# A change to a kernel

A Trainium2 kernel in raw Bass. Each change is traced through the code before it is run; then its result is given, and at the end why.

## The inputs

The reference program's inputs, by name, type and shape:

~~~text
L0_attn_hidden_states: float32 [4, 256, 512]
L0_attn_Wq: float32 [512, 4096]
L0_attn_bq: float32 [4096]
L0_attn_Wk: float32 [512, 4096]
L0_attn_bk: float32 [4096]
L0_attn_Wv: float32 [512, 4096]
L0_attn_bv: float32 [4096]
L0_attn_Wo: float32 [4096, 512]
L0_attn_bo: float32 [512]
L0_attn_gq: float32 [4096]
L0_attn_gk: float32 [4096]
L0_ffn_lora_A: float32 [8, 16, 512]
L0_ffn_lora_B: float32 [8, 512, 16]
L0_ffn_W: float32 [512, 512]
L0_ffn_bias: float32 [512]
L0_ffn_lora_weights: float32 [8]
L0_c: float32 [4, 512]
L0_wmod: float32 [512, 3072]
~~~

## The kernel

This version passes the check below. Parts that the changes do not touch are left out, as marked.

~~~python
import concourse.bass as bass
from concourse import mybir
from concourse.alu_op_type import AluOpType as ALU
from contextlib import ExitStack
F32 = mybir.dt.float32
F32R = mybir.dt.float32r
ACT = mybir.ActivationFunctionType
AX = mybir.AxisListType
B, S, D = 4, 256, 512
H, HD = 32, 128
INNER = H * HD
T = B * S
P = 128
KT = D // P
NT = T // P
QT = S // P
HALF = T // 2
NG = H // 2
UNITS = 2 * B
NU = NG * UNITS
LN_EPS, RMS_EPS = 1e-5, 1e-6
SOFTMAX_SCALE = HD ** -0.5
NR, RANK = 8, 16
LORA_SCALE = 2.0
PARTS = ((0, 0), (0, 1), (1, 0))
SA, CA, GA, SB, CB, GB = range(6)
LAST_PAIR_BEFORE = {4: (1, 2)}
LAST_PAIR_AFTER = {3: (0,), 4: (3, 4)}
def after(eng, sem, n):
    if isinstance(n, int) and n <= 0:
        return
    eng.wait_ge(sem, n)
def loop_peeled(eng, n, body):
    body(0)
    with eng.Fori(1, n - 1) as i:
        body(i)
    body(n - 1)
def adaln_block(nc, x, wq, bq, wk, bk, wv, bv, wo, bo, gq, gk, lora_a, lora_b, w_ffn, b_ffn,
                lora_w, c, wmod, out):
    ctx = ExitStack()
    with ctx:
        def sb(name, shape, dt=F32):
            return ctx.enter_context(nc.sbuf_tensor(name, shape, dt))
        def sem(name):
            return ctx.enter_context(nc.semaphore(name))
        qk_dram = nc.dram_tensor("qk_spill", [H, 2, P, T], F32, kind="Internal").ap()
        gate_dram = nc.dram_tensor("gate_rows", [2, B, D], F32, kind="Internal").ap()
        hT = [sb("hT_hi", [P, KT, T], F32R), sb("hT_lo", [P, KT, T], F32R)]
# ... lines 49 to 59 left out
        rk = sb("rk", [P, T])
        wstage = sb("wstage", [P, 4096])
        ident = sb("ident", [P, P])
        ones = sb("ones", [P, P])
# ... lines 64 to 69 left out
        mod1 = sb("mod1", [P, 2, KT, B])
# ... lines 71 to 74 left out
        rms = sb("rms", [P, 4, 2 * NT])
        qscale = sb("qscale", [P, 2, NT])
        rowmax = sb("rowmax", [P, 2, QT])
        negmax = sb("negmax", [P, 2, QT])
        rowsum = sb("rowsum", [P, 2, QT])
        rowinv = sb("rowinv", [P, 2, QT])
        lora_coef = sb("lora_coef", [P, 2])
        gate_row = sb("gate_row", [B, 2, D])
        gate_sign = sb("gate_sign", [B, 2, D])
        mod_row = gate_sign[:, :, :]
        w_raw = wstage[:, 0:2048].rearrange("p (j w k n) -> p j w k n", j=2, w=2, k=KT)
        ws = [t[:, :, :, 0:D].rearrange("p j w (k n) -> p j w k n", k=KT) for t in qks]
        square = attn[:, 0:4, :]
        sumsq = attn[:, 4:8, :]
        x_sb = qk_raw[:, :, :, :].rearrange("p j w t -> p (j w t)").rearrange("p (n d) -> p n d", n=NT)
        wmod_a = attn[:, :, :].rearrange("p n d -> p (n d)").rearrange("p (k m) -> p k m", k=KT)
        wmod_b = wstage[:, :].rearrange("p (k m) -> p k m", k=KT)
        h_tmp = [prob[:, n, :, :].rearrange("p q s -> p (q s)") for n in range(2)] + [
            rk[:, n * HALF:(n + 1) * HALF] for n in range(2)]
# ... lines 94 to 103 left out
        bank = [ctx.enter_context(nc.psum_tensor(f"bank{i}", [P, 512], F32)) for i in range(8)]
# ... lines 105 to 109 left out
        small_in, mod1_in, mod2_in = sem("small_in"), [sem(f"mod1_in{k}") for k in range(KT)], sem("mod2_in")
# ... lines 111 to 117 left out
        mod_row_mm, mod_row_ready = sem("mod_row_mm"), sem("mod_row_ready")
        mod_mm, mod_ready = sem("mod_mm"), sem("mod_ready")
        xn_ready, hT_mm, h_affine, hT_hi_ready, hT_lo_ready = (
            sem("xn_ready"), sem("hT_mm"), sem("h_affine"), sem("hT_hi_ready"), sem("hT_lo_ready"))
        w_in = [sem("w_in0"), sem("w_in1")]
        w_hi, w_lo = sem("w_hi"), sem("w_lo")
        proj_mm, squared, summed, scaled = sem("proj_mm"), sem("squared"), sem("summed"), sem("scaled")
        spilled = [sem("spilled0"), sem("spilled1")]
        rms_mm, rms_var, rms_root, rms_cols = sem("rms_mm"), sem("rms_var"), sem("rms_root"), sem("rms_cols")
        rk_mm, rk_ready = sem("rk_mm"), sem("rk_ready")
# ... lines 128 to 154 left out
        def at(ap, i):
            if isinstance(i, int):
                return ap[i]
            return ap[bass.ds(i, 1)].rearrange("o ... -> (o ...)") if len(ap.shape) == 1 else drop(ap[bass.ds(i, 1)])
        def drop(ap):
            names = "abcdefg"[:len(ap.shape) - 1]
            return ap.rearrange(f"o {' '.join(names)} -> (o {names[0]}) {' '.join(names[1:])}")
# ... lines 162 to 168 left out
            def load_w(h, j):
                for w in range(2):
                    sp.dma_start(w_raw[:, j, w], at(w_t[w], h)).then_inc(w_in[j], 16)
            for j in range(2):
                load_w(j, j)
            def load_qk(g, j):
                for w in (1, 0):
                    sp.dma_start(qk_raw[:, j, w, :], at(qk_dram, 2 * g + j)[w]).then_inc(qk_in[j], 16)
            def pair_a(g):
                for j in range(2):
                    h = 2 * g + j
                    if not (isinstance(g, int) and g == NG - 1):
                        after(sp, w_lo, 2 * h + 2)
                        load_w(h + 2, j)
                    if isinstance(g, int) and h == H - 1:
                        after(sp, spilled[0], 32 * NG)
                        load_qk(0, 0)
                    for w in range(2):
                        after(sp, scaled, 4 * h + 2 * w + 2)
                        sp.dma_start(at(qk_dram, h)[w], qk_raw[:, j, w, :]).then_inc(spilled[j], 16)
# ... lines 189 to 195 left out
            def pair_b(g):
                last = isinstance(g, int) and g == NG - 1
                if not last:
                    for j in range(2):
                        after(sp, qk_lo, 2 * (2 * g + j) + 2)
                        load_qk(g + 1, j)
                if isinstance(g, int) and g == 0:
                    after(sp, mod_ready, 4)
                    for i, m in enumerate((GA, GB)):
                        sp.dma_start(wmod_b[:, :, i * D:(i + 1) * D], wmod_t[:, :, m * D:(m + 1) * D]).then_inc(gate_w_in, 16)
                if last:
                    after(sp, gate_ready, 2)
                    sp.dma_start(gate_dram.rearrange("g b d -> b g d"), gate_row[:, :, :]).then_inc(gate_stored, 16)
                    sp.wait_ge(gate_stored, 16)
                    for m in range(2):
                        sp.dma_start(gates[:, m], gate_dram[m].rearrange("(a b) d -> a b d", a=1).to_broadcast([P, B, D])).then_inc(gate_in, 16)
# ... lines 212 to 215 left out
            def load_x(t):
                sp.dma_start(x_sb[:, t:t + 2, :], x_tiles[:, t:t + 2, :]).then_inc(x_again[t // 2], 16)
# ... lines 218 to 240 left out
        def _(pool):
# ... lines 242 to 248 left out
            def pair_a(g):
                for j in range(2):
                    h = 2 * g + j
                    for s in range(4):
                        after(pool, squared, 4 * h + s + 1)
                        after(pool, summed, 4 * h - 4 + s + 1)
                        if isinstance(g, int) and h == 0:
                            nc.gpsimd.tensor_copy(sumsq[:, s], square[:, s]).then_inc(summed, 1)
                        else:
                            nc.gpsimd.tensor_tensor(sumsq[:, s], sumsq[:, s], square[:, s], ALU.add).then_inc(summed, 1)
            def split_lo(dst, raw, hi, done):
                nc.gpsimd.tensor_tensor(dst, raw, hi.bitcast(F32), ALU.subtract).then_inc(done, 1)
            def norm_k(g, j):
                after(pool, qk_in[j], 32 * (g + 1))
                nc.gpsimd.tensor_tensor(qk_raw[:, j, 1, :], qk_raw[:, j, 1, :], rk[:, :], ALU.mult).then_inc(k_normed, 1)
            def lo_qk(g, j, parts=(0, 1)):
                for w in parts:
                    after(pool, qk_hi, 2 * (2 * g + j) + w + 1)
                    split_lo(qks[1][:, j, w, :], qk_raw[:, j, w, :], qks[0][:, j, w, :], qk_lo)
            def lo_wv(g):
                after(pool, wv_hi, g + 1)
                split_lo(wvs[1][:, :, :], wv_raw[:, :, :], wvs[0][:, :, :], wv_lo)
            def lo_wo(g):
                after(pool, wo_hi, g + 1)
                split_lo(wos[1][:, :, :], wo_raw[:, :, :], wos[0][:, :, :], wo_lo)
            lo_wv(0)
            loop_peeled(pool, NG, pair_a)
            lo_qk(0, 0, (0,))
            pool.wait_ge(k_normed, 1)
            norm_k(0, 1)
            pool.wait_ge(qk_lo, 2)
            lo_qk(0, 1)
            def pair_b(g):
                last = isinstance(g, int) and g == NG - 1
                if not last:
                    after(pool, wv_lo, g + 1)
                    pool.dma_start(wv_raw[:, :, :], at(wv_t, g + 1)).then_inc(wv_in, 16)
                    norm_k(g + 1, 0)
                    lo_wv(g + 1)
                    lo_qk(g + 1, 0)
                if last:
                    pool.wait_ge(lora_hi, 1)
                    split_lo(lora_as[1], lora_a_raw, lora_as[0], lora_lo)
                    pool.wait_ge(gate_in, 32)
                    for t in range(6):
                        x_and_attn(t)
                lo_wo(g)
                if not last:
                    after(pool, wo_lo, g + 1)
                    pool.dma_start(wo_raw[:, :, :], at(wo_t, g + 1)).then_inc(wo_in, 16)
                    norm_k(g + 1, 1)
                    lo_qk(g + 1, 1)
            def x_and_attn(t):
                pool.wait_ge(attn_added, 8 * (NG - 2) + t + 1)
                nc.gpsimd.tensor_tensor(attn[:, t], attn[:, t], gates[:, 0, t // QT], ALU.mult).then_inc(attn_gated, 1)
                pool.wait_ge(attn_gated, t + 1)
                pool.wait_ge(x_again[t // 2], 16)
                nc.gpsimd.tensor_tensor(attn[:, t], attn[:, t], x_sb[:, t, :], ALU.add).then_inc(x_under, 1)
# ... lines 307 to 309 left out
            def add_last(b):
                for t in (2 * b, 2 * b + 1):
                    pool.wait_ge(last_gated, t + 1)
                    nc.gpsimd.tensor_tensor(x_sb[:, t], x_sb[:, t], attn[:, t], ALU.add).then_inc(x_done, 1)
# ... lines 314 to 317 left out
            for b in range(B):
                after(pool, x_biased, 2 * b - 2)
                nc.gpsimd.tensor_tensor(gb_bias[:, b % 2], gates[:, 1, b], bias_bc, ALU.mult).then_inc(bias_gated, 1)
                pool.wait_ge(bias_gated, b + 1)
                for t in (2 * b, 2 * b + 1):
                    pool.wait_ge(xn2, t + 1)
                    nc.gpsimd.tensor_tensor(x_sb[:, t], x_sb[:, t], gb_bias[:, b % 2], ALU.add).then_inc(x_biased, 1)
                if b >= 1:
                    for t in (2 * b - 2, 2 * b - 1):
                        pool.wait_ge(x_biased, t + 1)
                        pool.wait_ge(out_gated, t + 1)
                        nc.gpsimd.tensor_tensor(attn[:, t], attn[:, t], x_sb[:, t], ALU.add).then_inc(out_ready, 1)
        @block.scalar
        def _(act):
# ... lines 332 to 336 left out
            act.wait_ge(cT_mm, 1)
            nc.scalar.activation(silu[:, 1, :], bank[0][:, 0:KT * B], ACT.Exp, scale=-1.0).then_inc(c_exp, 1)
            for half in range(2):
                act.wait_ge(stat_ready, half + 1)
                nc.scalar.activation(norm[:, 1, 4 * half:4 * half + 4], norm[:, 0, 4 * half:4 * half + 4], ACT.Sqrt).then_inc(root_ready, 1)
            def copy_mod_row(n, ps):
                act.wait_ge(mod_row_mm, n + 1)
                nc.scalar.activation(mod_row[:, n % 2, :], ps[0:B, :], ACT.Copy).then_inc(mod_row_ready, 1)
            for m in range(2):
                copy_mod_row(m, bank[5 + m])
            for n in range(2 * KT):
                half, k = divmod(n, KT)
                act.wait_ge(hT_mm, n + 1)
                if n == 0:
                    act.wait_ge(mod_ready, 2)
                if n >= 4:
                    act.wait_ge(hT_lo_ready, n - 3)
                for i in range(2):
                    b = 2 * half + i
                    nc.scalar.activation(h_tmp[n % 4][:, i * S:(i + 1) * S], bank[n][:, i * S:(i + 1) * S], ACT.Identity,
                                         scale=mod1[:, 1, k, b:b + 1], bias=mod1[:, 0, k, b:b + 1]).then_inc(h_affine, 1)
            def pair_a(g):
                for j in range(2):
                    h = 2 * g + j
                    for s in range(4):
                        w = s // 2
                        after(act, proj_mm, 4 * h + s + 1)
                        after(act, summed, 4 * h - 4 + s + 1)
                        if s == 0:
                            after(act, vec_now_a, h + 1)
                        nc.scalar.activation(square[:, s], bank[4 * j + s][:, :], ACT.Square,
                                             bias=vec_now[:, j, w:w + 1]).then_inc(squared, 1)
            def hi_copy(dst, src, done):
                nc.scalar.activation(dst, src, ACT.Copy).then_inc(done, 1)
            def hi_wv(g):
                after(act, wv_in, 16 * (g + 1))
                after(act, v_mm, 8 * g)
                hi_copy(wvs[0][:, :, :], wv_raw[:, :, :], wv_hi)
            def hi_wo(g):
                after(act, wo_in, 16 * (g + 1))
                after(act, wo_mm, 8 * g)
                hi_copy(wos[0][:, :, :], wo_raw[:, :, :], wo_hi)
            def hi_qk(g, j, w):
                h = 2 * g + j
                if w:
                    after(act, k_normed, h + 1)
                else:
                    after(act, qk_in[j], 32 * (g + 1))
                after(act, score_mm, 4 * (h - 1))
                if isinstance(g, int) and g == 0:
                    act.wait_ge(proj_mm, 4 * (H - 1 + j))
                hi_copy(qks[0][:, j, w, :], qk_raw[:, j, w, :], qk_hi)
            def hi_v(n, s):
                after(act, v_mm, n + 1)
                hi_copy(v[0][:, s, :], aux_bank[s % 2][:, 0:2 * HD], v_hi)
            def exp(g, u, i):
                b = i % B
                after(act, negmax_done, u + 1)
                after(act, pT_mm, u - 1)
                for q in range(QT):
                    t = QT * b + q
                    nc.scalar.activation(prob[:, i % 2, q, :], s_bank[i % 2][:, q * S:(q + 1) * S], ACT.Exp,
                                         scale=qscale[:, 0, t:t + 1], bias=negmax[:, i % 2, q:q + 1],
                                         accum_out=rowsum[:, i % 2, q:q + 1]).then_inc(exp_done, 1)
            def hi_pT(u, i):
                after(act, pT_mm, u + 1)
                after(act, o_mm, u - 1)
                hi_copy(pT[0][:, i % 2, :, :], pT_bank[i % 2][:, :].rearrange("p (k q) -> p k q", k=QT), pT_hi)
            def hi_o(u, i, h):
                j, b = divmod(i, B)
                after(act, o_mm, u + 1)
                if b == 0:
                    after(act, vec_now_b, h + 1)
                nc.scalar.activation(oT[0][:, j, b * S:(b + 1) * S], o_bank[i % 2][:, 0:S], ACT.Identity,
                                     bias=vec_now[:, j, 4:5]).then_inc(o_hi, 1)
            def root(b):
                act.wait_ge(var2, b + 1)
                nc.scalar.activation(norm[:, 1, 2 * b:2 * b + 2], norm[:, 0, 2 * b:2 * b + 2], ACT.Sqrt).then_inc(root2, 1)
            def apply_norm(b):
                act.wait_ge(norm2_ready, b + 1)
                for t in (2 * b, 2 * b + 1):
                    nc.scalar.activation(attn[:, t, :], x_sb[:, t, :], ACT.Identity, scale=norm[:, 2, t:t + 1],
                                         bias=norm[:, 3, t:t + 1]).then_inc(xn2, 1)
            hi_wv(0)
            loop_peeled(act, NG, pair_a)
            hi_qk(0, 0, 0)
            for s in range(2):
                hi_v(s, s)
            act.wait_ge(rms_var, 1)
            nc.scalar.activation(rms[:, 1, :], rms[:, 0, :], ACT.Sqrt).then_inc(rms_root, 1)
            for s in range(2, 4):
                hi_v(s, s)
            hi_qk(0, 0, 1)
            for s in range(4, NT):
                hi_v(s, s)
            hi_qk(0, 1, 0)
            hi_qk(0, 1, 1)
            exp(0, 0, 0)
            exp(0, 1, 1)
            hi_pT(0, 0)
            exp(0, 2, 2)
            def pair_b(g):
                first, last = isinstance(g, int) and g == 0, isinstance(g, int) and g == NG - 1
                for i in range(UNITS):
                    u = UNITS * g + i
                    if not (last and i + 1 >= UNITS):
                        hi_pT(u + 1, (i + 1) % UNITS)
                    if i == 0 and not last:
                        hi_wv(g + 1)
                    if i in (1, 2) and not last:
                        hi_qk(g + 1, 0, i - 1)
                    if i == 4:
                        hi_wo(g)
                    if i in (5, 6) and not last:
                        hi_qk(g + 1, 1, i - 5)
                    if not (last and i + 3 >= UNITS):
                        exp(g, u + 3, (i + 3) % UNITS)
                    hi_o(u, i, 2 * g + i // B)
                    if first and i < 2:
                        copy_mod_row(2 + i, aux_bank[i])
                    if i >= B and not last:
                        for t in range(2):
                            s = 2 * (i - B) + t
                            hi_v(8 * (g + 1) + s, s)
                    if last:
                        if i == 0:
                            act.wait_ge(lora_in, 16 * (1 + NR))
                            act.wait_ge(v_mm, 8 * NG)
                            hi_copy(lora_as[0], lora_a_raw, lora_hi)
                        for n in LAST_PAIR_BEFORE.get(i, ()) + LAST_PAIR_AFTER.get(i, ()):
                            hi_ffn(n)
                        if i > B + 1:
                            root(i - B - 2)
                        if i == UNITS - 1:
                            apply_norm(0)
            def hi_ffn(n):
                act.wait_ge(ffn_mm, n + 1)
                if n == 0:
                    act.wait_ge(coef_ready, 1)
                    nc.scalar.activation(bT[0], aux_bank[0][:, :], ACT.Copy, scale=lora_coef[:, 1:2]).then_inc(ffn_hi, 1)
                else:
                    hi_copy(ffnT[0][:, n - 1, :], aux_bank[n % 2][:, :], ffn_hi)
# ... lines 479 to 502 left out
        def _(dve):
            steps = [0]
            def link(ins):
                steps[0] += 1
                ins.then_inc(dve_step, 1)
                dve.wait_ge(dve_step, steps[0])
            def newton(y, var, tmp):
                link(nc.vector.tensor_tensor(tmp, y, y, ALU.mult))
                link(nc.vector.tensor_tensor(tmp, tmp, var, ALU.mult))
                link(nc.vector.tensor_scalar(tmp, tmp, -0.5, 1.5, ALU.mult, ALU.add))
                return nc.vector.tensor_tensor(y, y, tmp, ALU.mult)
# ... lines 514 to 519 left out
            def modulation(dst, ps, n):
                cols = ps[:, 0:2 * KT * B].rearrange("p (m k b) -> p m k b", m=2, k=KT)
                dve.wait_ge(mod_mm, n + 1)
                nc.vector.tensor_copy(dst[:, 0], cols[:, 0]).then_inc(mod_ready, 1)
                nc.vector.tensor_scalar(dst[:, 1], cols[:, 1], 1.0, None, ALU.add).then_inc(mod_ready, 1)
# ... lines 525 to 541 left out
            for half in range(2):
                start_norm(half)
            def split_w(g, j):
                h = 2 * g + j
                after(dve, w_in[j], 32 * (g + 1))
                after(dve, proj_mm, 4 * (h - 1))
                for w in range(2):
                    nc.vector.tensor_copy(ws[0][:, j, w], w_raw[:, j, w]).then_inc(w_hi, 1)
                for w in range(2):
                    after(dve, w_hi, 2 * h + w + 1)
                    nc.vector.tensor_tensor(ws[1][:, j, w], w_raw[:, j, w], ws[0][:, j, w].bitcast(F32),
                                            ALU.subtract).then_inc(w_lo, 1)
            def take_vectors(h, j, done):
                src = vec[:, :, h:h + 1] if isinstance(h, int) else vec[:, :, bass.ds(h, 1)]
                nc.vector.tensor_scalar(vec_now[:, j, :], src.rearrange("p a o -> p (a o)"), 1.0, None, ALU.mult).then_inc(done, 1)
            dve.wait_ge(small_in, 96)
            nc.vector.tensor_scalar(lora_coef[:, 1:2], lora_coef[:, 0:1], LORA_SCALE, None, ALU.mult).then_inc(coef_ready, 1)
            dve.wait_ge(vec_mm, 1)
            nc.vector.tensor_copy(vec[:, :, :], bank[4][:, 0:5 * H].rearrange("p (a h) -> p a h", a=5)).then_inc(vec_ready, 1)
            modulation(mod1, bank[7], 0)
            split_w(0, 0)
            dve.wait_ge(vec_ready, 1)
            for n in range(2 * KT):
                half, k = divmod(n, KT)
                dve.wait_ge(h_affine, 2 * n + 2)
                hi = hT[0][:, k, half * HALF:(half + 1) * HALF]
                nc.vector.tensor_copy(hi, h_tmp[n % 4]).then_inc(hT_hi_ready, 1)
                dve.wait_ge(hT_hi_ready, n + 1)
                nc.vector.tensor_tensor(hT[1][:, k, half * HALF:(half + 1) * HALF], h_tmp[n % 4], hi.bitcast(F32),
                                        ALU.subtract).then_inc(hT_lo_ready, 1)
            def pair_a(g):
                for j in range(2):
                    h = 2 * g + j
                    if j == 0:
                        split_w(g, 1)
                    elif not (isinstance(g, int) and g == NG - 1):
                        split_w(g + 1, 0)
                    after(dve, squared, 4 * (h - 1))
                    take_vectors(h, j, vec_now_a)
                    after(dve, spilled[j], 32 * g)
                    after(dve, vec_now_a, h + 1)
                    for s in range(4):
                        w, half = divmod(s, 2)
                        after(dve, squared, 4 * h + s + 1)
                        nc.vector.tensor_scalar(qk_raw[:, j, w, half * HALF:(half + 1) * HALF], bank[4 * j + s][:, :],
                                                vec_now[:, j, w:w + 1], vec_now[:, j, 2 + w:3 + w],
                                                ALU.add, ALU.mult).then_inc(scaled, 1)
            loop_peeled(dve, NG, pair_a)
            def lo_v(n, s):
                after(dve, v_hi, n + 1)
                nc.vector.tensor_tensor(v[1][:, s, :], aux_bank[s % 2][:, 0:2 * HD], v[0][:, s, :].bitcast(F32),
                                        ALU.subtract).then_inc(v_lo, 1)
            for s in range(2):
                lo_v(s, s)
            dve.wait_ge(rms_mm, 1)
            nc.vector.tensor_scalar(rms[:, 0, :], bank[2][:, 0:2 * NT], 1.0 / INNER, RMS_EPS, ALU.mult, ALU.add).then_inc(rms_var, 1)
            dve.wait_ge(rms_root, 1)
            link(nc.vector.reciprocal(rms[:, 2, :], rms[:, 1, :]))
            newton(rms[:, 2, :], rms[:, 0, :], rms[:, 3, :]).then_inc(rms_cols, 1)
            dve.wait_ge(rms_cols, 1)
            nc.vector.tensor_scalar(qscale[:, 0, :], rms[:, 2, 0:NT], SOFTMAX_SCALE, None, ALU.mult)
            nc.vector.tensor_scalar(qscale[:, 1, :], rms[:, 2, 0:NT], -SOFTMAX_SCALE, None, ALU.mult)
            for s in range(2, 4):
                lo_v(s, s)
            dve.wait_ge(rk_mm, 1)
            for i in range(2):
                nc.vector.tensor_copy(rk[:, i * HALF:(i + 1) * HALF], bank[i][:, :]).then_inc(rk_ready, 1)
            dve.wait_ge(qk_in[0], 32)
            dve.wait_ge(rk_ready, 2)
            nc.vector.tensor_tensor(qk_raw[:, 0, 1, :], qk_raw[:, 0, 1, :], rk[:, :], ALU.mult).then_inc(k_normed, 1)
            for s in range(4, 6):
                lo_v(s, s)
            dve.wait_ge(qk_hi, 2)
            nc.vector.tensor_tensor(qks[1][:, 0, 1, :], qk_raw[:, 0, 1, :], qks[0][:, 0, 1, :].bitcast(F32),
                                    ALU.subtract).then_inc(qk_lo, 1)
            for s in range(6, NT):
                lo_v(s, s)
            def maxima(u, i):
                b = i % B
                after(dve, score_mm, u + 1)
                nc.vector.tensor_reduce(rowmax[:, i % 2, :], s_bank[i % 2][:, :].rearrange("p (q s) -> p q s", q=QT),
                                        AX.X, ALU.max).then_inc(max_done, 1)
                after(dve, max_done, u + 1)
                nc.vector.tensor_tensor(negmax[:, i % 2, :], rowmax[:, i % 2, :], qscale[:, 1, QT * b:QT * (b + 1)],
                                        ALU.mult).then_inc(negmax_done, 1)
            def normalise(u, i):
                after(dve, exp_done, QT * (u + 1))
                nc.vector.reciprocal(rowinv[:, i % 2, :], rowsum[:, i % 2, :]).then_inc(inv_done, 1)
                after(dve, inv_done, u + 1)
                for q in range(QT):
                    last = nc.vector.tensor_scalar(prob[:, i % 2, q, :], prob[:, i % 2, q, :], rowinv[:, i % 2, q:q + 1],
                                                   None, ALU.mult)
                last.then_inc(prob_ready, 1)
            def lo_pT(u, i):
                after(dve, pT_hi, u + 1)
                nc.vector.tensor_tensor(pT[1][:, i % 2, :, :], pT_bank[i % 2][:, :].rearrange("p (k q) -> p k q", k=QT),
                                        pT[0][:, i % 2, :, :].bitcast(F32), ALU.subtract).then_inc(pT_lo, 1)
            def lo_o(u, i, h):
                j, b = divmod(i, B)
                after(dve, o_hi, u + 1)
                after(dve, vec_now_b, h + 1)
                nc.vector.scalar_tensor_tensor(out=oT[1][:, j, b * S:(b + 1) * S], in0=o_bank[i % 2][:, 0:S],
                                               scalar=vec_now[:, j, 4:5], in1=oT[0][:, j, b * S:(b + 1) * S].bitcast(F32),
                                               op0=ALU.add, op1=ALU.subtract).then_inc(o_lo, 1)
            def add_attn(g, t):
                after(dve, wo_mm, 8 * g + t + 1)
                nc.vector.tensor_tensor(attn[:, t, :], aux_bank[t % 2][:, :], attn[:, t, :], ALU.add).then_inc(attn_added, 1)
            def residual(b, before_stats=lambda: None):
                two = (2 * b, 2 * b + 1)
                for t in two:
                    dve.wait_ge(wo_mm, 8 * (NG - 1) + t + 1)
                    dve.wait_ge(x_under, t + 1)
                    nc.vector.tensor_tensor(x_sb[:, t, :], aux_bank[t % 2][:, :], gates[:, 0, b, :], ALU.mult).then_inc(last_gated, 1)
                if b == B - 1:
                    for t in two:
                        dve.wait_ge(last_gated, t + 1)
                        nc.vector.tensor_tensor(x_sb[:, t, :], x_sb[:, t, :], attn[:, t, :], ALU.add).then_inc(last_x_done, 1)
                before_stats()
                for t in two:
# ... lines 661 to 670 left out
            def norm_factors(b):
                two = slice(2 * b, 2 * b + 2)
                dve.wait_ge(root2, b + 1)
                link(nc.vector.reciprocal(norm[:, 2, two], norm[:, 1, two]))
                link(newton(norm[:, 2, two], norm[:, 0, two], norm[:, 3, two]))
                nc.vector.scalar_tensor_tensor(out=norm[:, 3, two], in0=mv[:, two, 0], scalar=-1.0, in1=norm[:, 2, two],
                                               op0=ALU.mult, op1=ALU.mult).then_inc(norm2_ready, 1)
            maxima(0, 0)
            maxima(1, 1)
            normalise(0, 0)
            normalise(1, 1)
            lo_pT(0, 0)
            maxima(2, 2)
            normalise(2, 2)
            def pair_b(g):
                first, last = isinstance(g, int) and g == 0, isinstance(g, int) and g == NG - 1
                for i in range(UNITS):
                    u = UNITS * g + i
                    if not (last and i + 1 >= UNITS):
                        lo_pT(u + 1, (i + 1) % UNITS)
                    if not (last and i + 3 >= UNITS):
                        maxima(u + 3, (i + 3) % UNITS)
                    if i < B and not first:
                        for t in (2 * i, 2 * i + 1):
                            add_attn(g - 1, t)
                    if not (last and i + 3 >= UNITS):
                        normalise(u + 3, (i + 3) % UNITS)
                    if i % B == 0:
                        after(dve, o_hi, UNITS * (g - 1) + i + B)
                        take_vectors(2 * g + i // B, i // B, vec_now_b)
                    lo_o(u, i, 2 * g + i // B)
                    if i >= B and not last:
                        for s in (2 * (i - B), 2 * (i - B) + 1):
                            lo_v(8 * (g + 1) + s, s)
                    if first and i == B - 1:
                        modulation(mod2, aux_bank[0], 1)
                        dve.wait_ge(bo_in, 16)
                    if first and i == UNITS - 1:
                        clamp_gates()
                    if last:
                        for n in LAST_PAIR_BEFORE.get(i, ()) + LAST_PAIR_AFTER.get(i, ()):
                            lo_ffn(n)
                        if i > B:
                            residual(i - B - 1, before_stats=lambda: norm_factors(i - B - 2) if i > B + 1 else None)
# ... lines 715 to 740 left out
            def finish(b):
                for t in (2 * b, 2 * b + 1):
                    dve.wait_ge(out_mm, t + 1)
                    nc.vector.tensor_tensor(attn[:, t, :], bank[4 + t % 2][:, :], gates[:, 1, b, :], ALU.mult).then_inc(out_gated, 1)
                    if t >= 6:
                        dve.wait_ge(out_gated, t + 1)
                        dve.wait_ge(x_biased, t + 1)
                        nc.vector.tensor_tensor(attn[:, t, :], attn[:, t, :], x_sb[:, t, :], ALU.add).then_inc(out_ready_last, 1)
            lo_h2(0)
            norm_factors(2)
# ... lines 751 to 760 left out
        def _(pe):
            mm = nc.tensor.matmul
            def product(out_, lhs, rhs, steps):
                n = len(steps) * len(PARTS)
                for i, (k, (a, b)) in enumerate([(k, p) for k in steps for p in PARTS]):
                    last = mm(out_, lhs(a, k), rhs(b, k), start=i == 0, stop=i == n - 1)
                return last
            pe.wait_ge(ident_ready, 2)
            pe.wait_ge(c_in, 16)
            for k in range(KT):
                last = nc.tensor.transpose(bank[0][:, k * B:(k + 1) * B], c_row[:, k * P:(k + 1) * P], ident[0:B, 0:B])
            last.then_inc(cT_mm, 1)
            def mod_rows(ps, w, m, ready=()):
                for k in range(KT):
                    if ready:
                        pe.wait_ge(ready[k], 16)
                    last = mm(ps[0:B, :], cT[:, k, :], w[:, k, m * D:(m + 1) * D], start=k == 0, stop=k == KT - 1)
                return last
            def mod_columns(ps):
                for m in range(2):
                    for k in range(KT):
                        n = m * KT + k
                        last = nc.tensor.transpose(ps[:, n * B:(n + 1) * B], mod_row[:, m, k * P:(k + 1) * P], ident[0:B, 0:B])
                return last
            def x_transposes(n):
                half, k = divmod(n, KT)
                pe.wait_ge(xn_ready, 4 * half + 4)
                for t in range(4):
                    last = nc.tensor.transpose(bank[n][:, t * P:(t + 1) * P], x_sb[:, 4 * half + t, k * P:(k + 1) * P], ident[:])
                last.then_inc(hT_mm, 1)
            pe.wait_ge(cT_ready, 1)
            for n in range(KT):
                x_transposes(n)
            pe.wait_ge(small_in, 96)
            for i in range(5):
                last = nc.tensor.transpose(bank[4][:, i * H:(i + 1) * H], vec_rows[:, i, :], ident[0:H, 0:H])
            last.then_inc(vec_mm, 1)
            for m in range(2):
                mod_rows(bank[5 + m], wmod_a, m, mod1_in).then_inc(mod_row_mm, 1)
            pe.wait_ge(mod_row_ready, 2)
            mod_columns(bank[7]).then_inc(mod_mm, 1)
            pe.wait_ge(vec_ready, 1)
            for n in range(KT, 2 * KT):
                if n == 2 * KT - 1:
                    pe.wait_ge(mod_ready, 2)
                x_transposes(n)
            def pair_a(g):
                for j in range(2):
                    h = 2 * g + j
                    for w in range(2):
                        after(pe, w_lo, 2 * h + w + 1)
                        after(pe, scaled, 4 * (h - 2) + 2 * w + 2)
                        steps = [(k, i, half) for k in range(KT) for i in range(len(PARTS)) for half in range(2)]
                        if isinstance(g, int) and h == 0:
                            steps.sort(key=lambda step: step[2])
                        for k, i, half in steps:
                            a, b = PARTS[i]
                            if isinstance(g, int) and h == 0 and w == 0:
                                pe.wait_ge(hT_lo_ready, KT * half + k + 1)
                            done = k == KT - 1 and i == len(PARTS) - 1
                            last = mm(bank[4 * j + 2 * w + half][:, :], ws[a][:, j, w, k, :],
                                      hT[b][:, k, half * HALF:(half + 1) * HALF],
                                      start=k == 0 and i == 0, stop=done)
                            if done:
                                last.then_inc(proj_mm, 1)
            loop_peeled(pe, NG, pair_a)
            def values(g, s):
                n = 8 * g + s
                after(pe, wv_lo, g + 1)
                if s == 0 and isinstance(g, int) and g == 1:
                    pe.wait_ge(mod_ready, 4)
                if s < 2 and isinstance(g, int) and g == 0:
                    pe.wait_ge(scaled, 4 * H)
                elif s >= 2 or (isinstance(g, int) and g == 1):
                    after(pe, v_lo, n - 1)
                else:
                    after(pe, attn_added, 8 * (g - 2) + 6 + s + 1)
                product(aux_bank[s % 2][:, 0:2 * HD], lambda a, k: hT[a][:, k, s * P:(s + 1) * P],
                        lambda b, k: wvs[b][:, k, :], range(KT)).then_inc(v_mm, 1)
            for s in range(2):
                values(0, s)
            for t in range(2 * NT):
                if t % 4 == 0:
                    pe.wait_ge(summed, 4 * (H - 1) + t // 4 + 1)
                last = mm(bank[2][:, t:t + 1], sumsq[:, t // 4, (t % 4) * P:(t % 4 + 1) * P], ones[:, 0:1], start=True, stop=True)
            last.then_inc(rms_mm, 1)
            for s in range(2, 4):
                values(0, s)
            pe.wait_ge(rms_cols, 1)
            for t in range(NT):
                last = mm(bank[t // 4][:, (t % 4) * P:(t % 4 + 1) * P], rms[:, 2, NT + t:NT + t + 1].to_broadcast([P, P]),
                          ident[:], start=True, stop=True)
            last.then_inc(rk_mm, 1)
            for s in range(4, NT):
                values(0, s)
            def scores(g, u, i):
                j, b = divmod(i, B)
                if b == 0:
                    after(pe, qk_lo, 2 * (2 * g + j) + 2)
                for q in range(QT):
                    rows = slice(b * S + q * P, b * S + (q + 1) * P)
                    last = product(s_bank[i % 2][:, q * S:(q + 1) * S], lambda a, _: qks[a][:, j, 0, rows],
                                   lambda a, _: qks[a][:, j, 1, b * S:(b + 1) * S], [0])
                last.then_inc(score_mm, 1)
            def transposes(u, i):
                after(pe, prob_ready, u + 1)
                after(pe, pT_lo, u - 1)
                for k in range(QT):
                    for q in range(QT):
                        last = nc.tensor.transpose(pT_bank[i % 2][:, k * S + q * P:k * S + (q + 1) * P],
                                                   prob[:, i % 2, q, k * P:(k + 1) * P], ident[:])
                last.then_inc(pT_mm, 1)
            def weigh(g, u, i):
                j, b = divmod(i, B)
                after(pe, pT_lo, u + 1)
                after(pe, v_lo, 8 * g + 2 * b + 2)
                after(pe, o_lo, u - 1)
                product(o_bank[i % 2][:, 0:S], lambda a, k: v[a][:, 2 * b + k, j * HD:(j + 1) * HD],
                        lambda a, k: pT[a][:, i % 2, k, :], range(QT)).then_inc(o_mm, 1)
            def project(g, t):
                after(pe, wo_lo, g + 1)
# ... lines 882 to 892 left out
                product(aux_bank[t % 2][:, :], lambda a, j: oT[a][:, j, t * P:(t + 1) * P],
                        lambda a, j: wos[a][:, j, :], range(2)).then_inc(wo_mm, 1)
            def ffn_weights(n):
                ps = aux_bank[n % 2]
# ... lines 897 to 914 left out
            def gate_rows():
                pe.wait_ge(gate_w_in, 32)
                for m in range(2):
                    pe.wait_ge(v_lo, 16 + m - 1)
                    mod_rows(aux_bank[m], wmod_b, m).then_inc(gate_mm, 1)
            pe.wait_ge(rk_ready, 2)
            scores(0, 0, 0)
            scores(0, 1, 1)
            transposes(0, 0)
            scores(0, 2, 2)
            def pair_b(g):
                first, last = isinstance(g, int) and g == 0, isinstance(g, int) and g == NG - 1
                for i in range(UNITS):
                    u = UNITS * g + i
                    if not (last and i + 1 >= UNITS):
                        transposes(u + 1, (i + 1) % UNITS)
                    if not (last and i + 3 >= UNITS):
                        scores(g + (i + 3) // UNITS, u + 3, (i + 3) % UNITS)
                    if i < B and not first:
                        for t in (2 * i, 2 * i + 1):
                            project(g - 1, t)
                    if last:
                        for n in LAST_PAIR_BEFORE.get(i, ()):
                            ffn_weights(n)
                    if i < B and first:
                        if i < 2:
                            pe.wait_ge(mod2_in, 16)
                            pe.wait_ge(v_lo, 8)
                            mod_rows(aux_bank[i], wmod_b, i).then_inc(mod_row_mm, 1)
                        elif i == 2:
                            pe.wait_ge(mod_row_ready, 4)
                            mod_columns(aux_bank[0]).then_inc(mod_mm, 1)
                    weigh(g, u, i)
                    if last:
                        for n in LAST_PAIR_AFTER.get(i, ()):
                            ffn_weights(n)
                    if i >= B and not last:
                        for s in (2 * (i - B), 2 * (i - B) + 1):
                            values(g + 1, s)
                    if first and i == UNITS - 1:
                        gate_rows()
                    if i > B and last:
                        for t in (2 * (i - B - 1), 2 * (i - B - 1) + 1):
                            project(g, t)
# ... lines 959 to 984 left out
_INS = ["L0_attn_hidden_states", "L0_attn_Wq", "L0_attn_bq", "L0_attn_Wk", "L0_attn_bk", "L0_attn_Wv", "L0_attn_bv",
        "L0_attn_Wo", "L0_attn_bo", "L0_attn_gq", "L0_attn_gk", "L0_ffn_lora_A", "L0_ffn_lora_B", "L0_ffn_W",
        "L0_ffn_bias", "L0_ffn_lora_weights", "L0_c", "L0_wmod"]
def kernel(**inputs):
# ... lines 989 to 993 left out
    for name in _INS:
        a = np.ascontiguousarray(inputs[name])
        arrays[f"in_{name}"] = a
        args.append(nc.dram_tensor(f"in_{name}", a.shape, mybir.dt.from_np(a.dtype), kind="ExternalInput").ap())
    args.append(nc.dram_tensor("out_x", (B, S, D), F32, kind="ExternalOutput").ap())
# ... lines 999 to 1002 left out
~~~

## The check

Each version is built for the chip and then run in the instruction-level simulator with its race detector on. The run must end, and the outputs must be finite and agree with the reference within bounds. A version can fail by a data race, a semaphore race, a deadlock, NaN or inf, wrong values, a read of memory that it has not written, or a refusal by the build. The simulator fills memory that was never written with NaN and refuses most reads of bytes that still belong to an earlier tile.

## Change 1, to the kernel above

~~~diff
--- before.py
+++ after.py
@@ -78,6 +78,7 @@
         negmax = sb("negmax", [P, 2, QT])
         rowsum = sb("rowsum", [P, 2, QT])
         rowinv = sb("rowinv", [P, 2, QT])
+        exp_table = sb("exp_table", [P, 1])
         lora_coef = sb("lora_coef", [P, 2])
         gate_row = sb("gate_row", [B, 2, D])
         gate_sign = sb("gate_sign", [B, 2, D])
@@ -271,6 +272,11 @@
             def lo_wo(g):
                 after(pool, wo_hi, g + 1)
                 split_lo(wos[1][:, :, :], wo_raw[:, :, :], wos[0][:, :, :], wo_lo)
+            pool.wait_ge(w_in[0], 32)
+            for w in range(2):
+                nc.gpsimd.tensor_copy(ws[0][:, 0, w], w_raw[:, 0, w]).then_inc(w_hi, 1)
+                pool.wait_ge(w_hi, w + 1)
+                split_lo(ws[1][:, 0, w], w_raw[:, 0, w], ws[0][:, 0, w], w_lo)
             lo_wv(0)
             loop_peeled(pool, NG, pair_a)
             lo_qk(0, 0, (0,))
@@ -340,10 +346,9 @@
                 act.wait_ge(stat_ready, half + 1)
                 nc.scalar.activation(norm[:, 1, 4 * half:4 * half + 4], norm[:, 0, 4 * half:4 * half + 4], ACT.Sqrt).then_inc(root_ready, 1)
             def copy_mod_row(n, ps):
-                act.wait_ge(mod_row_mm, n + 1)
+                act.wait_ge(mod_row_mm, max(n, 1))
                 nc.scalar.activation(mod_row[:, n % 2, :], ps[0:B, :], ACT.Copy).then_inc(mod_row_ready, 1)
-            for m in range(2):
-                copy_mod_row(m, bank[5 + m])
+            copy_mod_row(0, bank[5])
             for n in range(2 * KT):
                 half, k = divmod(n, KT)
                 act.wait_ge(hT_mm, n + 1)
@@ -360,7 +365,10 @@
                     h = 2 * g + j
                     for s in range(4):
                         w = s // 2
-                        after(act, proj_mm, 4 * h + s + 1)
+                        if isinstance(g, int) and h == 0:
+                            act.wait_ge(proj_mm, 4)
+                        else:
+                            after(act, proj_mm, 4 * h + s + 1)
                         after(act, summed, 4 * h - 4 + s + 1)
                         if s == 0:
                             after(act, vec_now_a, h + 1)
@@ -424,17 +432,22 @@
                 hi_v(s, s)
             act.wait_ge(rms_var, 1)
             nc.scalar.activation(rms[:, 1, :], rms[:, 0, :], ACT.Sqrt).then_inc(rms_root, 1)
-            for s in range(2, 4):
-                hi_v(s, s)
+            nc.scalar.activation(exp_table[:, :], ones[:, 0:1], ACT.Exp)
+            hi_v(2, 2)
+            act.wait_ge(rk_mm, 1)
+            nc.scalar.activation(rk[:, HALF:T], bank[1][:, :], ACT.Copy).then_inc(rk_ready, 1)
+            hi_v(3, 3)
             hi_qk(0, 0, 1)
-            for s in range(4, NT):
-                hi_v(s, s)
+            hi_v(4, 4)
+            exp(0, 0, 0)
+            hi_v(5, 5)
+            exp(0, 1, 1)
             hi_qk(0, 1, 0)
+            hi_v(6, 6)
+            hi_pT(0, 0)
             hi_qk(0, 1, 1)
-            exp(0, 0, 0)
-            exp(0, 1, 1)
-            hi_pT(0, 0)
             exp(0, 2, 2)
+            hi_v(7, 7)
             def pair_b(g):
                 first, last = isinstance(g, int) and g == 0, isinstance(g, int) and g == NG - 1
                 for i in range(UNITS):
@@ -556,10 +569,11 @@
                 nc.vector.tensor_scalar(vec_now[:, j, :], src.rearrange("p a o -> p (a o)"), 1.0, None, ALU.mult).then_inc(done, 1)
             dve.wait_ge(small_in, 96)
             nc.vector.tensor_scalar(lora_coef[:, 1:2], lora_coef[:, 0:1], LORA_SCALE, None, ALU.mult).then_inc(coef_ready, 1)
+            dve.wait_ge(mod_row_mm, 1)
+            nc.vector.tensor_copy(mod_row[:, 1, :], bank[6][0:B, :]).then_inc(mod_row_ready, 1)
             dve.wait_ge(vec_mm, 1)
             nc.vector.tensor_copy(vec[:, :, :], bank[4][:, 0:5 * H].rearrange("p (a h) -> p a h", a=5)).then_inc(vec_ready, 1)
             modulation(mod1, bank[7], 0)
-            split_w(0, 0)
             dve.wait_ge(vec_ready, 1)
             for n in range(2 * KT):
                 half, k = divmod(n, KT)
@@ -573,6 +587,8 @@
                 for j in range(2):
                     h = 2 * g + j
                     if j == 0:
+                        if isinstance(g, int) and g == 0:
+                            dve.wait_ge(w_lo, 2)
                         split_w(g, 1)
                     elif not (isinstance(g, int) and g == NG - 1):
                         split_w(g + 1, 0)
@@ -601,21 +617,17 @@
             dve.wait_ge(rms_cols, 1)
             nc.vector.tensor_scalar(qscale[:, 0, :], rms[:, 2, 0:NT], SOFTMAX_SCALE, None, ALU.mult)
             nc.vector.tensor_scalar(qscale[:, 1, :], rms[:, 2, 0:NT], -SOFTMAX_SCALE, None, ALU.mult)
-            for s in range(2, 4):
-                lo_v(s, s)
+            lo_v(2, 2)
             dve.wait_ge(rk_mm, 1)
-            for i in range(2):
-                nc.vector.tensor_copy(rk[:, i * HALF:(i + 1) * HALF], bank[i][:, :]).then_inc(rk_ready, 1)
+            nc.vector.tensor_copy(rk[:, 0:HALF], bank[0][:, :]).then_inc(rk_ready, 1)
             dve.wait_ge(qk_in[0], 32)
             dve.wait_ge(rk_ready, 2)
             nc.vector.tensor_tensor(qk_raw[:, 0, 1, :], qk_raw[:, 0, 1, :], rk[:, :], ALU.mult).then_inc(k_normed, 1)
-            for s in range(4, 6):
-                lo_v(s, s)
+            lo_v(3, 3)
             dve.wait_ge(qk_hi, 2)
             nc.vector.tensor_tensor(qks[1][:, 0, 1, :], qk_raw[:, 0, 1, :], qks[0][:, 0, 1, :].bitcast(F32),
                                     ALU.subtract).then_inc(qk_lo, 1)
-            for s in range(6, NT):
-                lo_v(s, s)
+            lo_v(4, 4)
             def maxima(u, i):
                 b = i % B
                 after(dve, score_mm, u + 1)
@@ -678,10 +690,13 @@
             maxima(0, 0)
             maxima(1, 1)
             normalise(0, 0)
+            lo_v(5, 5)
             normalise(1, 1)
+            lo_v(6, 6)
             lo_pT(0, 0)
             maxima(2, 2)
             normalise(2, 2)
+            lo_v(7, 7)
             def pair_b(g):
                 first, last = isinstance(g, int) and g == 0, isinstance(g, int) and g == NG - 1
                 for i in range(UNITS):
@@ -770,10 +785,8 @@
             for k in range(KT):
                 last = nc.tensor.transpose(bank[0][:, k * B:(k + 1) * B], c_row[:, k * P:(k + 1) * P], ident[0:B, 0:B])
             last.then_inc(cT_mm, 1)
-            def mod_rows(ps, w, m, ready=()):
-                for k in range(KT):
-                    if ready:
-                        pe.wait_ge(ready[k], 16)
+            def mod_rows(ps, w, m, tiles=range(KT)):
+                for k in tiles:
                     last = mm(ps[0:B, :], cT[:, k, :], w[:, k, m * D:(m + 1) * D], start=k == 0, stop=k == KT - 1)
                 return last
             def mod_columns(ps):
@@ -789,14 +802,18 @@
                     last = nc.tensor.transpose(bank[n][:, t * P:(t + 1) * P], x_sb[:, 4 * half + t, k * P:(k + 1) * P], ident[:])
                 last.then_inc(hT_mm, 1)
             pe.wait_ge(cT_ready, 1)
-            for n in range(KT):
-                x_transposes(n)
+            for k in range(KT):
+                if k == KT // 2:
+                    for n in range(KT):
+                        x_transposes(n)
+                pe.wait_ge(mod1_in[k], 16)
+                for m in range(2):
+                    last = mod_rows(bank[5 + m], wmod_a, m, (k,))
+            last.then_inc(mod_row_mm, 1)
             pe.wait_ge(small_in, 96)
             for i in range(5):
                 last = nc.tensor.transpose(bank[4][:, i * H:(i + 1) * H], vec_rows[:, i, :], ident[0:H, 0:H])
             last.then_inc(vec_mm, 1)
-            for m in range(2):
-                mod_rows(bank[5 + m], wmod_a, m, mod1_in).then_inc(mod_row_mm, 1)
             pe.wait_ge(mod_row_ready, 2)
             mod_columns(bank[7]).then_inc(mod_mm, 1)
             pe.wait_ge(vec_ready, 1)
@@ -804,25 +821,35 @@
                 if n == 2 * KT - 1:
                     pe.wait_ge(mod_ready, 2)
                 x_transposes(n)
+            def project_qk(j, w, k, i, half):
+                a, b = PARTS[i]
+                first, done = k == 0 and i == 0, k == KT - 1 and i == len(PARTS) - 1
+                ins = mm(bank[4 * j + 2 * w + half][:, :], ws[a][:, j, w, k, :],
+                         hT[b][:, k, half * HALF:(half + 1) * HALF], start=first, stop=done)
+                if done:
+                    ins.then_inc(proj_mm, 1)
+            def first_head():
+                for half in range(2):
+                    for k in range(KT):
+                        for w in range(2):
+                            if half == 0 and k == 0:
+                                pe.wait_ge(w_lo, w + 1)
+                            pe.wait_ge(hT_lo_ready, KT * half + k + 1)
+                            for i in range(len(PARTS)):
+                                project_qk(0, w, k, i, half)
             def pair_a(g):
                 for j in range(2):
                     h = 2 * g + j
+                    if isinstance(g, int) and h == 0:
+                        first_head()
+                        continue
                     for w in range(2):
                         after(pe, w_lo, 2 * h + w + 1)
                         after(pe, scaled, 4 * (h - 2) + 2 * w + 2)
-                        steps = [(k, i, half) for k in range(KT) for i in range(len(PARTS)) for half in range(2)]
-                        if isinstance(g, int) and h == 0:
-                            steps.sort(key=lambda step: step[2])
-                        for k, i, half in steps:
-                            a, b = PARTS[i]
-                            if isinstance(g, int) and h == 0 and w == 0:
-                                pe.wait_ge(hT_lo_ready, KT * half + k + 1)
-                            done = k == KT - 1 and i == len(PARTS) - 1
-                            last = mm(bank[4 * j + 2 * w + half][:, :], ws[a][:, j, w, k, :],
-                                      hT[b][:, k, half * HALF:(half + 1) * HALF],
-                                      start=k == 0 and i == 0, stop=done)
-                            if done:
-                                last.then_inc(proj_mm, 1)
+                        for k in range(KT):
+                            for i in range(len(PARTS)):
+                                for half in range(2):
+                                    project_qk(j, w, k, i, half)
             loop_peeled(pe, NG, pair_a)
             def values(g, s):
                 n = 8 * g + s
@@ -844,14 +871,13 @@
                     pe.wait_ge(summed, 4 * (H - 1) + t // 4 + 1)
                 last = mm(bank[2][:, t:t + 1], sumsq[:, t // 4, (t % 4) * P:(t % 4 + 1) * P], ones[:, 0:1], start=True, stop=True)
             last.then_inc(rms_mm, 1)
-            for s in range(2, 4):
-                values(0, s)
+            values(0, 2)
             pe.wait_ge(rms_cols, 1)
             for t in range(NT):
                 last = mm(bank[t // 4][:, (t % 4) * P:(t % 4 + 1) * P], rms[:, 2, NT + t:NT + t + 1].to_broadcast([P, P]),
                           ident[:], start=True, stop=True)
             last.then_inc(rk_mm, 1)
-            for s in range(4, NT):
+            for s in range(3, 5):
                 values(0, s)
             def scores(g, u, i):
                 j, b = divmod(i, B)
@@ -920,8 +946,11 @@
             pe.wait_ge(rk_ready, 2)
             scores(0, 0, 0)
             scores(0, 1, 1)
+            for s in range(5, 7):
+                values(0, s)
             transposes(0, 0)
             scores(0, 2, 2)
+            values(0, 7)
             def pair_b(g):
                 first, last = isinstance(g, int) and g == 0, isinstance(g, int) and g == NG - 1
                 for i in range(UNITS):
~~~

### Trace

1. The hunks in order.
   - New SBUF tile `exp_table` [P,1].
   - Pool gains the split of head 0's weights (`w_in[0]`, `w_hi`, `w_lo`, `ws`).
   - `copy_mod_row` waits `max(n, 1)`; ACT copies only `bank[5]`.
   - ACT's head 0 squares wait `proj_mm` 4.
   - ACT's start of phase b is reordered, with a dummy Exp and a copy of half of `rk` from `bank[1]`.
   - DVE copies `bank[6]` to `mod_row[:, 1]`, loses `split_w(0, 0)`, and waits `w_lo` 2 before `split_w(0, 1)`.
   - DVE's `lo_v` calls and `rk` copy are reordered.
   - PE interleaves the modulation rows over banks 5 and 6, with one `mod_row_mm` increment.
   - PE gets `first_head`, in order half, k, w over banks 0 to 3.
   - PE's `values` calls are spread among the scores.

2. Pool's weight split. `pool.wait_ge(w_in[0], 32)` covers both DMAs of `load_w(0, 0)`. The next increments of that semaphore come from `load_w(2, 0)`, behind `w_lo` 2. Pool raises `w_hi` to 1 and waits 1, subtracts (`w_lo` 1), then raises `w_hi` to 2 and waits 2 (`w_lo` 2). Could DVE's `w_hi` increments satisfy a Pool wait? DVE makes its first one in `split_w(0, 1)`, behind `dve.wait_ge(w_lo, 2)`, so no. DVE then waits 3 and 4, as `2 * h + w + 1` with h=1 gives. All operands are SBUF, legal for Pool. Whether a left-out line aliases another early buffer onto `qks` cannot be read here.

3. Modulation rows. `mod_row_mm` reaches 1 at the last matmul (k=3, m=1). The Trainium skill's TensorE page says matmuls complete in program order, so bank 5 is complete too. Banks 5 and 6 accumulate separately, and a `start` clears only its own bank. Later increments give 2 and 3 in `pair_b(0)`, and `copy_mod_row(2)` and `copy_mod_row(3)` wait 2 and 3. `mod_row_ready` gets one increment from ACT and one from DVE; PE waits 2, which needs both. Later values are 3 and 4, with a wait at 4. The counts agree.

4. Is there a cycle at the start? PE: `mod_row_mm`, vector transposes, `vec_mm`, then `mod_row_ready` 2. DVE needs `mod_row_mm` 1, then `vec_mm` 1, and its `mod_row_ready` increment precedes the second. `mod_mm` follows for `modulation`, after DVE raised `vec_ready`. Printed lines contain no cycle. `x_transposes(5)` and `(6)` reuse banks 5 and 6 after `mod_row_ready` 2; `(4)` after `vec_ready`; `(7)` after `mod_ready` 2. These reuses are ordered.

5. `first_head`, by hand. `x_transposes(n)` writes `bank[n]`, so banks 0 to 3 hold the transposed x of half 0, k=0..3. ACT reads `bank[n]` in its affine loop: `h_tmp[n % 4]...bank[n]...then_inc(h_affine, 1)`. DVE then makes hi and lo: `dve.wait_ge(h_affine, 2 * n + 2)`, ending with `hT_lo_ready` at n+1. `project_qk` writes `bank[4 * j + 2 * w + half]`.
   - half 0, k=0, w=0: waits `w_lo` 1 and `hT_lo_ready` 1, writes bank 0. ACT's n=0 read is closed.
   - half 0, k=0, w=1: waits `w_lo` 2 and `hT_lo_ready` 1, writes bank 2 with `start=True`.
   - half 0, k=2: the first wait of 3 on `hT_lo_ready`, too late for that first write.
   - half 1, k=0: `hT_lo_ready` 5, writes banks 1 and 3, whose reads (n=1, n=3) are closed by then.

6. Is ACT's read of bank 2 (n=2) ordered before PE's write for w=1? `hT_lo_ready` 1 requires `h_affine` 2, which ACT posts after its two n=0 activations; n=2's posts are 5 and 6. DVE may post lo 1 while ACT is still at n=1 or n=2.

7. Could another wait cover it? PE's preceding waits are `vec_ready` 1, `xn_ready` 8 and `mod_ready` 2. `mod_ready` 2 is what lets ACT begin n=0, so it gives nothing about n=2. `w_lo` 2 comes from Pool, whose printed split depends on `w_in[0]` and its own `w_hi`; Pool cannot touch PSUM. The older DVE `split_w(0, 0)` also preceded the affine loop; the protection formerly came from w=0 consuming all waits up to `hT_lo_ready` 8 before w=1 began. That order is removed by this hunk. Nothing printed orders the two accesses.

8. Consequence: PE's write and ACT's read share bank 2, all quadrants. The Trainium skill's PSUM page makes a TensorE write beside a ScalarE read of one bank and quadrant a collision, with wrong data. Even without overlap in time, PE may overwrite the transposed x before it is read.

9. Head 0's squares. `proj_mm` rises in the order banks 0, 2, 1, 3. ACT waits 4 before any square, so no bank is read early. DVE scales after `squared`, and the count stays 4 per head.

10. The start of phase b. `rk_ready` gets one increment each from DVE and ACT, and every printed wait is 2. PE's chain: scores 0 and 1, `values` 5 (`v_lo` 4) and 6 (`v_lo` 5), transposes 0 (`prob_ready` 1), scores 2, `values` 7 (`v_lo` 6). DVE supplies `lo_v(5)` after `normalise(0, 0)`, fed by ACT's `exp(0, 0, 0)` and `hi_v(5, 5)`; `normalise(1, 1)` follows `exp(0, 1, 1)`; `lo_v(6, 6)` needs `hi_v(6, 6)`, which ACT reaches before `hi_pT`. All advance, no cycle. The dummy Exp reads `ones`, which PE already used before `rms_mm`, upstream of ACT's `rms_var` wait.

11. Forecast: the fault at bank 2 is a missing order present on every schedule, met at the first w=1 matmul of head 0. Finite wrong values could follow, but the race detector should meet the unordered pair first. The other counts hold on the printed lines.

Verdict before the run: it fails with a data race (chance of passing: 5 in 100).

### Result

The version failed with a data race.

~~~text
PsumBankConflict: PSUM bank conflict (core 0): PE WRITE(bank2) and the earlier Activation READ(bank2) both use PSUM bank 2, partitions 0-31, and nothing orders them: the earlier instruction is Activation instruction #17 and engine PE is only synchronized with Activation instructions through #13.
Prior Instruction I-615 : ACT Activation out=[dt.float32@rk_set+256:[[1024, 128], [1, 256]]] in=[dt.float32@bank2_set+256:[[512, 128], [1, 256]], dt.float32@mod1_set+9:[[32, 128], [1, 1]], dt.float32@mod1_set+25:[[32, 128], [1, 1]], 0] func=ActivationFunctionType.Identity  update:S[h_affine]++1
Current Instruction I-2337 :  PE Matmult wait:S[hT_lo_ready]>=1 out=[dt.float32@bank2_set:[[512, 128], [1, 512]]] in=[dt.float32r@hT_hi_set:[[4096, 128], [1, 512]], dt.float32r@qk_hi_set+1024:[[4096, 128], [1, 128]]] start_tensor_calc=True stop_tensor_calc=False tile_size=(128, 128) tile_position=(0, 0) 
~~~

## Trying a fix

Steps 5 to 7 found this: I-2337 is `first_head`'s w=1 matmul into bank 2 behind `hT_lo_ready` 1, and I-615 is ACT's affine read for n=2. Every bank `2 * w + half` needs `hT_lo_ready` at `2 * w + half + 1` before its first write; only bank 2 lacks it.

~~~diff
--- before.py
+++ after.py
@@ -835,5 +835,5 @@
                             if half == 0 and k == 0:
                                 pe.wait_ge(w_lo, w + 1)
-                            pe.wait_ge(hT_lo_ready, KT * half + k + 1)
+                            pe.wait_ge(hT_lo_ready, max(KT * half + k, 2 * w + half) + 1)
                             for i in range(len(PARTS)):
                                 project_qk(0, w, k, i, half)
~~~

The first write to bank 2 now waits for `hT_lo_ready` 3, which follows both ACT reads for n=2. The other waits keep enough for banks 0, 1 and 3. PE has issued all `x_transposes` by then, so ACT and DVE can reach 3 without it and no cycle arises. The remaining risk is a second fault in the reordered start of phase b or in a left-out alias of `qks`; the printed counts there hold. Chance of passing: 88 in 100.

The patched version passed the check.

The run confirms that this wait was the only obstacle to passing in the simulator; nothing was run on a chip. It cures the fault: bank 2 is first written after both reads for n=2. All hunks of the change stay. Given up is some overlap: in half 0, the w=1 matmuls of k=0, and the k=1 matmuls queued behind them, now wait until DVE has finished n=2.

## Why change 1 failed

The rule is in the Trainium skill's PSUM page and the message: a TensorE write and a ScalarE read of one bank and quadrant must be ordered. Before the change, the w=0 pass waited on `hT_lo_ready` up to 8 before w=1 touched bank 2. A chip is exposed to harm: colliding reads return wrong data, and an early `start` matmul overwrites the transposed x.

The trace in hindsight. The forecast was right, and steps 5 to 7 decided it. One false remark: step 7 says "The older DVE `split_w(0, 0)` also preceded the affine loop". It preceded only DVE's own hi/lo loop. ACT's affine loop needed `mod_ready` 2, which `modulation` raises before that split, so ACT could start first. The conclusion does not rest on it.

Step 2 left a possible alias of `qks` in unprinted lines open. The patched version keeps Pool's split and the reordered phase b, and its run reported neither a race nor a deadlock; that settles them for the simulator only.

To carry over. When a matmul loop nest is reordered, recompute, for the first write to each PSUM bank or buffer, which earlier accesses of it by other engines the waits already passed really cover; an earlier pass over another index may have supplied the missing order.
